# Graph transformer layer with two message-passing rounds and routed experts

A Trainium2 kernel in raw Bass, and a series of changes to it. Each change is traced through the code, then its result is given.

Each message-passing round splits the edge chunks into gathered chunks, whose source rows Pool fetches by indirect DMA, and dense chunks, for which an adjacency slab is built. For 810 dense chunks, DVE's `lo_hot` and ACT's `moving` fill ring slots in `build`, PE multiplies them in `build_chunk`, and DVE's `add_chunk` adds the product into the slab. For gathered steps, DVE's `half_hots` writes masks into `hots`, and PE's `gathered` multiplies them with the rows in `gath`; `all_rows` then closes the layer with an edge list whose masks `hot` lie in the same `hots`. Semaphore counts (`s_lo`, `s_mv`, `s_bmm`, `s_bev`, `s_hm`, `s_hu`) order the engines, with `CREDIT` and `BLD` as offsets for the slots that are free at the start. The later phases mix in attention, route rows to experts and normalise the result.

## The inputs

The reference program's inputs, by name, type and shape:

~~~text
x: float32 [6250, 256]
src: int32 [200000]
dst: int32 [200000]
edge_weight: float32 [200000]
L0_gnn_W1: float32 [256, 256]
L0_gnn_W2: float32 [256, 256]
L0_mix_wq: float32 [256, 256]
L0_mix_wk: float32 [256, 256]
L0_mix_wv: float32 [256, 256]
L0_mix_wo: float32 [256, 256]
L0_mix_bo: float32 [256]
L0_mix_ln_k_g: float32 [64]
L0_mix_ln_k_b: float32 [64]
L0_mix_ln_v_g: float32 [64]
L0_mix_ln_v_b: float32 [64]
L0_ffn_gate_w: float32 [256, 16]
L0_ffn_gate_b: float32 [16]
L0_ffn_w1: float32 [16, 256, 512]
L0_ffn_b1: float32 [16, 512]
L0_ffn_w2: float32 [16, 512, 256]
L0_ffn_b2: float32 [16, 256]
L0_ffn_gamma: float32 [256]
L0_ffn_beta: float32 [256]
~~~

## The kernel

This version passes the check below. Parts that the changes do not touch are left out, as marked.

~~~python
from contextlib import ExitStack
import concourse.bass as bass
from concourse import mybir
F32 = mybir.dt.float32
I32 = mybir.dt.int32
ALU = mybir.AluOpType
ACT = mybir.ActivationFunctionType
AX = mybir.AxisListType
P = 128
N = 6250
D = 256
E = 200000
T = -(-N // P)
NP = T * P
HD = 64
H2 = 2 * D // HD
X = 16
FF = 512
ST = (2 * NP) // P + X - 1
NO_SLOT = 1 << 20
RW = D + 4
NONE = 2 * NP
EPS = 1e-5
REG = NP + P
CT = 7
NC = T // CT
assert NC * CT == T and T % 2 == 1 and ST % 2 == 1
QT = 4
QK = 6
Q = P // QT
UG = QT * QK
GU = 32
HK = 3
HB = 3
STEPS = GU * QK
NU = 27
KB = 30
LR = 10
MR = 10
W = 7
WT = W * T
C0 = GU * UG
DC = NU * KB
NCH = C0 + DC + 6
EP = NCH * P
CG = 1
DG = NCH // 2
RING = 5
SLOTS = RING * QT
BLD = 3
CREDIT = 12
AHEAD = 4
EARLY = 2
FAR = 1.0e6
FG = 4
FR = NCH // FG
FSTEPS = 2 * (FR * T + 1)
MMP = 99
MMC = NCH // MMP
assert EP >= E and 2 * DG == NCH and MMP * MMC == NCH and FR * FG == NCH
KV = 2
KVT = (T - 1) // KV
assert KV * KVT + 1 == T and KVT + 2 < NU
assert KB % LR == 0 and KB % 5 == 0 and QK % HK == 0 and FG * P <= HB * HK * P
class Links:
    def __init__(self, eng, sem):
        self.eng, self.sem, self.at, self.n = eng, sem, 0, 0
    def link(self, ins):
        ins.then_inc(self.sem, 1)
        self.n += 1
        self.eng.wait_ge(self.sem, self.at + self.n)
    def post(self, ins):
        ins.then_inc(self.sem, 1)
        self.n += 1
    def until(self, back):
        self.eng.wait_ge(self.sem, self.at + (self.n - back))
    def turn(self, i, per):
        self.at = self.base + i * per
        self.n = 0
    def enter(self):
        self.base = self.at + self.n
    def leave(self, turns, per):
        assert self.n == per, self.n
        self.at, self.n = self.base + turns * per, 0
def in_pairs(eng, half, tile):
    for b in range(2):
        tile(b, b, 0, False)
    with eng.Fori(1, half) as j:
        for b in range(2):
            tile(j * 2 + b, b, j, False)
    tile(half * 2, 0, half, True)
# ... lines 92 to 99 left out
def wait_from(eng, sem, value):
    if not isinstance(value, int) or value > 0:
        eng.wait_ge(sem, value)
def cols(a, start, n):
    return a[:, start:start + n] if isinstance(start, int) else a[:, bass.ds(start, n)]
def gps_layer(nc, x, src_t, dst_t, dst_g, wt_t, w1t, gw2, wq, wkv_t, wo_t, bo, kv_g, kv_b,
              gate_w, gate_b, w1, b1_t, w2, b2, gamma, beta, out):
    with ExitStack() as ctx:
        def sb(name, shape, dt=F32):
            return ctx.enter_context(nc.sbuf_tensor(name, shape, dt))
        def sem(name):
            return ctx.enter_context(nc.semaphore(name))
        def dram(name, shape, dt=F32):
            return nc.dram_tensor(name, shape, dt, kind="Internal").ap()
        sums = ctx.enter_context(nc.psum_tensor("sums", [P, 1024], F32))
        bank = [sums[:, 0:512], sums[:, 512:1024]]
        bank += [ctx.enter_context(nc.psum_tensor(f"bank{n}", [P, 512], F32))[:] for n in range(2, 8)]
        bld, app, plg, pld = [bank[2], bank[3], bank[5]], bank[4], bank[6], bank[7]
        kvt, kvm, kvs = bank[2], bank[3], bank[5]
        xn_d = dram("xn_d", [NP, D])
        h1_d = dram("h1_d", [NP, D])
        slab_d = dram("slab_d", [NU * P, T * P])
        sched_d = dram("sched_d", [NCH, 2], I32)
        ys_d = dram("ys_d", [X * REG + (X - 1) * P, RW])
        eo_d = dram("eo_d", [2 * NP, D])
        t0s = sb("t0s", [P, T * D])
        t1s = sb("t1s", [P, T * RW])
        pa = sb("pa", [P, T * P + SLOTS * D])
        build = sb("build", [P, LR * P + MR * WT + WT])
        l1tab = sb("l1tab", [P, 3 * DC])
        srcs = sb("srcs", [P, C0], I32)
        dstf = sb("dstf", [P, C0])
        wts = sb("wts", [P, NCH])
        mnmx = sb("mnmx", [MMP, MMC, 2], I32)
        fst = sb("fst", [1, FR + 2], I32)
        ftm = sb("ftm", [1, FR + 1], I32)
        fcol = sb("fcol", [1, FR + 1], I32)
        flo = sb("flo", [1, 2], I32)
        t0_i = sb("t0_i", [P, GU + NU], I32)
        drow = sb("drow", [P, 2, GU + NU])
        hots = sb("hots", [P, HB * HK * P])
        hot = [hots[:, k * P:(k + 1) * P] for k in range(FG)]
        hoth = [hots[:, b * HK * P:(b + 1) * HK * P].rearrange("p (k j q) -> p k j q", k=HK, q=Q) for b in range(HB)]
        hotp = [[sb(f"hotp{k}{h}", [P, P]) for h in range(2)] for k in range(2)]
        ob = [sb(f"ob{k}", [P, D]) for k in range(2)]
# ... lines 145 to 151 left out
        ones = sb("ones", [P, P])
        iota_n = sb("iota_n", [P, P])
        tcol0 = sb("tcol0", [P, T + 1])
        tok = sb("tok", [P, T])
        zero = sb("zero", [P, 1])
        w12 = sb("w12", [P, 2, D])
        scr = sb("scr", [P, 32])
        scr_p = sb("scr_p", [P, 1])
        st_b = sb("st_b", [P, CT, 6])
        mva = sb("mva", [P, T, 2])
        sda = sb("sda", [P, T])
        rsa = sb("rsa", [P, T])
        nba = sb("nba", [P, T])
        dkg = sb("dkg", [P, GU * QT])
        dkr = sb("dkr", [P, GU * QT])
        dk0 = sb("dk0", [P, GU + NU])
        reg = sb("reg", [P, 6])
        slab = pa[:, 0:T * P]
        slab3 = slab.rearrange("p (s q) -> p s q", q=P)
        gath = [pa[:, T * P + k * D:T * P + (k + 1) * D] for k in range(SLOTS)]
        lohot = [build[:, k * P:(k + 1) * P] for k in range(LR)]
        mvs = [build[:, LR * P + k * WT:LR * P + (k + 1) * WT] for k in range(MR)]
        iotaw = build[:, LR * P + MR * WT:]
        lo = l1tab[:, 0:DC]
        nkey = l1tab[:, DC:2 * DC]
        off = l1tab[:, 2 * DC:3 * DC].bitcast(I32)
        dgr = build[0:MMP, 0:MMC * P].bitcast(I32).rearrange("p (c e) -> p c e", e=P)
        w1t_s = build[:, 2560:3072].rearrange("p (a n) -> p a n", a=2)
        gw2_s = build[:, 3072:3584].rearrange("p (a n) -> p a n", a=2)
        dsti = t1s[:, 0:NCH].bitcast(I32)
        srcd = t1s[:, NCH:NCH + DC].bitcast(I32)
        g0 = T * P
        ext = pa[:, g0:g0 + 2 * NCH].bitcast(I32).rearrange("p (c m) -> p c m", m=2)
        bp = pa[:, g0 + 3200:g0 + 3200 + DC]
        src_i = pa[:, g0 + 4040:g0 + 4040 + DC].bitcast(I32)
        exc = build[:, 0:DC]
        dtmp = build[:, 850:850 + NU]
        gmx = build[:, 900:900 + GU * QT]
# ... lines 190 to 211 left out
        XR = 4
        YR = 2 * CT
# ... lines 214 to 221 left out
        def batch(k, n=1):
            a = build[:, 1284 + k * CT * X:1284 + (k + n) * CT * X]
            return a.rearrange("p (k q e) -> p k q e", k=n, e=X) if n > 1 else a.rearrange("p (q e) -> p q e", e=X)
        lgs = batch(0, 2)
        ne = batch(2)
# ... lines 227 to 233 left out
        posf = build[:, 2434:2434 + 2 * CT].rearrange("p (q k) -> p q k", k=2)
        iota_x = iota_n[:, 0:X]
        eoff = build[:, 2448:2464]
        fr = [build[:, 2464 + 4 * b:2468 + 4 * b] for b in range(XR)]
# ... lines 238 to 253 left out
        FS = 8
# ... lines 255 to 267 left out
        pairs = build[0:1, 3856:3857].bitcast(I32)
        s_wt = sem("s_wt"); s_wl = sem("s_wl"); s_pool = sem("s_pool"); s_pc = sem("s_pc"); s_dve = sem("s_dve")
        s_x = [sem(f"s_x{c}") for c in range(NC)]; s_xv = sem("s_xv"); s_xs = sem("s_xs"); s_xr = sem("s_xr")
        s_xn = sem("s_xn"); s_xst = sem("s_xst"); s_dst = sem("s_dst")
        s_sch = sem("s_sch"); s_sch_st = sem("s_sch_st"); s_sch_ld = sem("s_sch_ld"); s_tab = sem("s_tab")
        s_w = sem("s_w"); s_wc = sem("s_wc")
        s_lo = sem("s_lo"); s_mv = sem("s_mv"); s_mt = sem("s_mt"); s_bmm = sem("s_bmm"); s_bev = sem("s_bev")
        s_z = sem("s_z"); s_ap = sem("s_ap"); s_t1z = sem("s_t1z")
        s_obg = sem("s_obg"); s_hpg = sem("s_hpg"); s_plg = sem("s_plg"); s_pag = sem("s_pag")
# ... lines 277 to 297 left out
        def tile_of(step, shift):
            return nc.s_assert_within(step + shift, 0, T - 1,
                                      skip_runtime_bounds_check_because="it is a tile number")
        def first_row(eng):
            return (eng.value_load(flo[0:1, 0:1], min_val=0, max_val=FR),
                    eng.value_load(flo[0:1, 1:2], min_val=1, max_val=FR + 1))
        def row_of(first, j):
            return nc.s_assert_within(first + j, 0, FR, skip_runtime_bounds_check_because="the rows end with the last")
        def row_steps(eng, r):
            return (eng.value_load(cols(fst, r, 1), min_val=0, max_val=FSTEPS),
                    eng.value_load(cols(fst, r + 1, 1), min_val=1, max_val=FSTEPS))
        def total(eng):
            return eng.value_load(fst[0:1, FR + 1:FR + 2], min_val=1, max_val=FSTEPS)
        def window_of(eng, q):
            return eng.value_load(t0_i[0:1, q:q + 1], min_val=0, max_val=T - 2)
        SLOT1 = (("m", 4), ("m", 11), ("m", 18), ("m", 25), ("p", 0), ("p", 2), ("p", 4), ("p", 5))
        SLOT2 = (("p", 0), ("p", 1), ("p", 2), ("p", 3), ("p", 4), ("p", 5), ("p", 6), ("p", 3))
        def steps_at(i, where, n, layer):
            first, after = STEPS * i // NU, STEPS * (i + 1) // NU
            slots = sorted((SLOT2 if layer else SLOT1)[:after - first])
            return [first + k for k, slot in enumerate(slots) if slot == (where, n)]
        def kv_of(i):
            return KV if i < KVT else 1 if i == KVT else 0
        def rows(t, i):
            return t[i * P:(i + 1) * P, :] if isinstance(i, int) else t[bass.ds(i * P, P), :]
        def plane(p):
            return slab[:, p * CT * P:(p + 1) * CT * P]
# ... lines 325 to 331 left out
        def tails(eng, half):
            for e in range(half, X, 2):
                end = eng.value_load(ends[0:1, e:e + 1], min_val=e * REG, max_val=e * REG + NP)
                eng.dma_start(ys_d[bass.ds(end, P), :], blank).then_inc(s_zs, 16)
        def half_of(eng):
            return eng.value_load(pairs[0:1, 0:1], min_val=NP // P - 1, max_val=ST // 2 - 1) + 1
        def expert(eng, i):
            return eng.value_load(cols(eid, i, 1), min_val=0, max_val=X)
        def new_expert(eng, e, ready, load):
            eng.nop(nofuse=True)
            with eng.If(e < X):
                load(nc.s_assert_within(e, 0, X - 1, skip_runtime_bounds_check_because="just compared"))
            with eng.Else():
                eng.sem_inc(ready, 32)
        def w1_load(eng, e, b):
            def load(e):
                eng.dma_start(we1[b], w1[bass.ds(e, 1), :, :].rearrange("o (a p) f -> p (o a) f", p=P)
                              ).then_inc(s_e_w1[b], 16)
                eng.dma_start(be1[b], b1_t[bass.ds(e, 1), :, :].rearrange("o p a -> p (o a)")
                              ).then_inc(s_e_w1[b], 16)
            new_expert(eng, e, s_e_w1[b], load)
        def w2_load(eng, e, b):
            def load(e):
                eng.dma_start(we2[b], w2[bass.ds(e, 1), :, :].rearrange("o (a p) f -> p (o a) f", p=P)
                              ).then_inc(s_e_w2[b], 16)
                eng.dma_start(be2[b], b2[bass.ds(e, 1), :].rearrange("o d -> (o d)").partition_broadcast(P)
                              ).then_inc(s_e_w2[b], 16)
# ... lines 359 to 361 left out
        def _(sp):
            sp.dma_start(dgr, dst_g.rearrange("g c e -> (g c) e").rearrange("(p c) e -> p c e", p=MMP)).then_inc(s_sch_ld, 16)
            def block_rows(t, c):
                return t[c * (CT * P):(c + 1) * (CT * P), :].rearrange("(q p) d -> p q d", p=P)
            def block_sb(t, c):
                return t[:, c * (CT * D):(c + 1) * (CT * D)].rearrange("p (q d) -> p q d", d=D)
# ... lines 368 to 377 left out
            for i in range(NU):
                sp.wait_ge(s_bev, i * KB + KB + BLD)
                for p in range(CT):
                    sp.dma_start(rows(slab_d, i)[:, p * CT * P:(p + 1) * CT * P], plane(p)).then_inc(s_slab[p], 16)
# ... lines 382 to 386 left out
            def xn_load(u, b):
                sp.dma_start(xno[b], rows(xn_d, u)).then_inc(s_m_ld[b], 16)
            def slab_load(i, p):
                sp.dma_start(plane(p), rows(slab_d, i)[:, p * CT * P:(p + 1) * CT * P]).then_inc(s_slab[p], 16)
# ... lines 391 to 429 left out
            def slot_row(i):
                return sp.value_load(cols(erow, i, 1), min_val=0, max_val=X * REG + (X - 2) * P)
            def y_load(row, b):
                sp.dma_start(ys[b], ys_d[bass.ds(row, P), :]).then_inc(s_e_x[b], 16)
# ... lines 434 to 448 left out
            def f_load(i, b, n):
                wait_from(sp, s_f_out, i - (FS - 1))
                sp.dma_start(cr[b][:, D:3 * D].rearrange("p (k d) -> p k d", k=2),
                             rows(ekn, i)).then_inc(s_f_ld[b], 16)
# ... lines 453 to 456 left out
        def _(pool):
            pool.iota(iota_n[:], [[1, P]], base=0, channel_multiplier=0,
                      allow_small_or_imprecise_dtypes=True).then_inc(s_pool, 1)
            pool.iota(tcol0[:], [[P, T + 1]], base=0, channel_multiplier=0,
                      allow_small_or_imprecise_dtypes=True).then_inc(s_pool, 1)
            pool.iota(tok[:], [[P, T]], base=0, channel_multiplier=1,
                      allow_small_or_imprecise_dtypes=True).then_inc(s_pool, 1)
            pool.iota(iotaw.rearrange("p (s w) -> p s w", w=W), [[1, T], [T, W]], base=0, channel_multiplier=0,
                      allow_small_or_imprecise_dtypes=True).then_inc(s_pool, 1)
            pool.iota(fcol[:], [[FG, FR + 1]], base=0, channel_multiplier=0).then_inc(s_pool, 1)
            pool.memset(ident[:], 0.0).then_inc(s_pc, 1)
            pool.memset(tri[:], 0.0).then_inc(s_pc, 1)
            pool.memset(ones[:], 1.0).then_inc(s_pool, 1)
            pool.memset(zero[:], 0.0).then_inc(s_pool, 1)
            pool.wait_ge(s_pc, 2)
            pool.affine_select(out=ident[:], in_=ident[:], compare_op=ALU.not_equal, fill=1.0, base=0,
                               pattern=[[-1, P]], channel_multiplier=1).then_inc(s_pool, 1)
            pool.affine_select(out=tri[:], in_=tri[:], compare_op=ALU.is_ge, fill=1.0, base=0,
                               pattern=[[-1, P]], channel_multiplier=1).then_inc(s_pool, 1)
            pool.memset(slab, 0.0).then_inc(s_z, CT)
            pool.memset(t1s[:, NCH + DC:T * D], 0.0).then_inc(s_t1z, 1)
            pool.wait_ge(s_tab, 1)
            pool.memset(t1s[:, 0:NCH + DC], 0.0).then_inc(s_t1z, 1)
            pool.wait_ge(s_xst, 16 * NC)
            def gathers(s, layer, table):
# ... lines 482 to 488 left out
            def all_rows(layer, table):
                first, n_rows = first_row(pool)
                steps = total(pool)
                pool.wait_ge(s_hu, STEPS * (layer + 1))
                with pool.Fori(0, n_rows) as j:
                    r = row_of(first, j)
                    before, _ = row_steps(pool, r)
                    pool.wait_ge(s_fe, before + steps + 1 if layer else before + 1)
                    pool.nop(nofuse=True)
                    at = pool.value_load(cols(fcol, r, 1), min_val=0, max_val=NCH - FG)
                    for to, given in ((fsrc, src_t), (fdst, dst_t), (fwt, wt_t)):
                        pool.dma_start(to[:], cols(given, at, FG)).then_inc(s_fi, 16)
                    pool.wait_ge(s_fi, (n_rows + j + 1 if layer else j + 1) * 48)
                    pool.nop(nofuse=True)
                    for k in range(FG):
                        pool.indirect_dma_start(gath[k], None, table,
                                                bass.IndirectOffsetOnAxis(ap=fsrc[:, k:k + 1], axis=0)
                                                ).then_inc(s_fg, 16)
                pool.wait_ge(s_fg, (n_rows + n_rows if layer else n_rows) * (16 * FG))
                pool.nop(nofuse=True)
            for s in range(STEPS):
                gathers(s, 0, xn_d)
            all_rows(0, xn_d)
            pool.wait_ge(s_h1, 16 * NC)
            for s in range(STEPS):
                gathers(s, 1, h1_d)
            all_rows(1, h1_d)
            def keep(u):
                pool.wait_ge(s_d_x1, u + 1)
                pool.tensor_tensor(t0s[:, u * D:(u + 1) * D], x1s[u % XR], bet, ALU.add).then_inc(s_kept, 1)
# ... lines 519 to 534 left out
            def e_scatter(i, b, n, last):
                pool.wait_ge(s_e_ev, i + 1)
                pool.nop(nofuse=True)
                pool.indirect_dma_start(eo_d, bass.IndirectOffsetOnAxis(ap=eplc[b][:], axis=0), eo[b], None,
                                        bounds_check=NONE - 1, oob_is_err=False).then_inc(s_e_st[b], 16)
# ... lines 540 to 550 left out
        def _(act):
            for to, given in early:
                act.dma_start(to, given).then_inc(s_wt, 16)
            def norm_block(c):
                act.wait_ge(s_xr, c + 1)
                for t in range(c * CT, (c + 1) * CT):
                    a = t0s[:, t * D:(t + 1) * D]
                    ins = act.activation(a, a, ACT.Identity, bias=nba[:, t:t + 1], scale=rsa[:, t:t + 1])
                ins.then_inc(s_xn, 1)
            act.wait_ge(s_wt, 16 * len(early))
            act.activation(dstf[:], dsti[:, 0:C0], ACT.Copy).then_inc(s_dst, 1)
            for c in range(NC):
                act.wait_ge(s_xv, c + 1)
# ... lines 564 to 567 left out
            norm_block(NC - 1)
            def moving(c):
                a = mvs[c % MR]
                act.wait_ge(s_bmm, c - MR + 1 + CREDIT)
                act.activation(a, iotaw, ACT.Abs, bias=nkey[:, c:c + 1]).then_inc(s_mt, 1)
                act.wait_ge(s_mt, c + 1)
                act.activation(a, a, ACT.Relu, bias=ones[:, 0:1], scale=-1.0).then_inc(s_mv, 1)
            def blanks(i, p):
                act.wait_ge(s_ap, i * CT + p + 1)
                act.wait_ge(s_slab[p], i * 16 + 16)
                act.activation(plane(p), zero[:].broadcast_to([P, CT * P]), ACT.Copy).then_inc(s_z, 1)
            def takes(steps, layer):
                for s in steps:
                    if s % QK == QK - 1:
                        u = s // QK
                        g = GU * layer + u
                        act.wait_ge(s_hu, STEPS * layer + s + 1)
                        wait_from(act, s_plg, g)
                        act.nop(nofuse=True)
                        act.activation(ob[0][:], bank[u % 2][:, 0:D], ACT.Copy).then_inc(s_obg, 1)
            def take_dense(i, layer):
                d = NU * layer + i
                act.wait_ge(s_ap, d * CT + CT)
                wait_from(act, s_pld, d)
                act.nop(nofuse=True)
                act.activation(ob[1][:], app[:, 0:D], ACT.Copy).then_inc(s_obd, 1)
            act.wait_ge(s_pool, 9)
            act.wait_ge(s_tab, 1)
            for c in range(MR):
                moving(c)
            for i in range(NU):
                for m in range(KB):
                    if m + MR < KB:
                        moving(i * KB + m + MR)
                    takes(steps_at(i, "m", m, 0), 0)
                for p in range(CT):
                    if i < NU - 1:
                        for m in range(p * EARLY, min(MR, (p + 1) * EARLY)):
                            moving(i * KB + KB + m)
                        blanks(i, p)
                    takes(steps_at(i, "p", p, 0), 0)
                take_dense(i, 0)
            def turned(u):
                act.wait_ge(s_m_tp, u + 1)
                act.nop(nofuse=True)
                act.activation(xT, kvt[:, 0:D].rearrange("p (a q) -> p a q", a=2), ACT.Copy).then_inc(s_m_xT, 1)
            def squares(u):
                act.wait_ge(s_m_mm, u + 1)
                act.nop(nofuse=True)
                act.activation(sq, kvm, ACT.Square).then_inc(s_m_sq, 1)
            def roots(u):
                act.wait_ge(s_m_var, u + 1)
                act.activation(r8[:, 1, :], r8[:, 0, :], ACT.Sqrt).then_inc(s_m_sd, 1)
            act.wait_ge(s_acc, 1)
# ... lines 622 to 636 left out
            def x_turned(u):
                act.wait_ge(s_d_tp, u + 1)
                if u >= 2:
                    act.wait_ge(s_d_mm, u - 1)
                act.activation(xT4[u % 2], bank[u % 2], ACT.Copy).then_inc(s_d_oT, 1)
            def root(u):
                act.wait_ge(s_d_var, u + 1)
                f = fr[u % XR]
                act.activation(f[:, 1:2], f[:, 0:1], ACT.Sqrt).then_inc(s_d_sd, 1)
# ... lines 646 to 686 left out
            def e_turned(i, b):
                act.wait_ge(s_e_tp, i + 1)
                act.activation(cols(places, i, 1), ys[b][:, D:D + 1], ACT.Copy)
                act.activation(eyT[b], bank[b][:, 0:D].rearrange("p (a q) -> p a q", a=2), ACT.Copy
                               ).then_inc(s_e_yT, 1)
# ... lines 692 to 704 left out
            def f_norm(i, b):
                act.wait_ge(s_f_r, i + 1)
                act.activation(cy[b][1], cy[b][0], ACT.Identity, bias=crs[b][:, 3:4], scale=crs[b][:, 2:3]
                               ).then_inc(s_f_ln, 1)
            def f_store(i, b):
                act.wait_ge(s_f_out, i + 1)
                act.dma_start(rows(out, i), cy[b][3]).then_inc(s_f_st[b], 16)
            in_turns(act, T, FS, f_root)
            f_norm(T - 1, (T - 1) % FS)
            f_store(T - 2, (T - 2) % FS)
            f_store(T - 1, (T - 1) % FS)
        @block.tensor
        def _(pe):
            def transpose(ps, row_tile, signal=None):
                for a in range(2):
                    ins = pe.transpose(ps[:, a * P:(a + 1) * P], row_tile[:, a * P:(a + 1) * P], ident[:])
                if signal is not None:
                    ins.then_inc(signal, 1)
            pe.wait_ge(s_wt, 16 * len(early))
            for i in range(2):
                for a in range(2):
                    ins = pe.matmul(bank[6 + i][:, 0:D], w1t_s[:, a, i * P:(i + 1) * P], gw2_s[:, a, :],
                                    start=a == 0, stop=a == 1)
            ins.then_inc(s_w, 1)
            pe.wait_ge(s_pool, 9)
            pe.wait_ge(s_tab, 1)
            def build_chunk(c):
                pe.wait_ge(s_lo, c + 1)
                pe.wait_ge(s_mv, c + 1)
                pe.wait_ge(s_bev, c + 1)
                pe.matmul(bld[c % BLD][:, 0:WT], lohot[c % LR], mvs[c % MR], start=True, stop=True
                          ).then_inc(s_bmm, 1)
            def apply(i, p, table, layer):
                d = NU * layer + i
                if p == 0 and d > 0:
                    pe.wait_ge(s_obd, d)
                if layer == 0:
                    pe.wait_ge(s_bev, i * KB + KB + BLD)
                else:
                    pe.wait_ge(s_slab[p], i * 16 + 16 * NU + 16)
                for s in range(p * CT, (p + 1) * CT):
# ... lines 746 to 748 left out
            def gathered(s, layer):
                u, k = s // QK, s % QK
                g = STEPS * layer + s
                if k == 0 and GU * layer + u >= 2:
                    pe.wait_ge(s_obg, GU * layer + u - 1)
                if k % HK == 0:
                    pe.wait_ge(s_hm, g // HK + 1)
                pe.wait_ge(s_g[g % RING], 16 * QT * (g // RING + 1))
                for j in range(QT):
                    ins = pe.matmul(bank[u % 2][j * Q:(j + 1) * Q, 0:D], hoth[g // HK % HB][:, k % HK, j, :],
                                    gath[g % RING * QT + j], start=k == 0, stop=k == QK - 1)
                ins.then_inc(s_hu, 1)
# ... lines 761 to 776 left out
            def all_gathered(steps, layer):
                for s in steps:
                    gathered(s, layer)
                    if s % QK == 1 and s > QK:
                        place_gathered(s // QK - 1, layer)
            def all_rows(layer):
                first, n_rows = first_row(pe)
                steps = total(pe)
                with pe.Fori(0, n_rows) as j:
                    r = row_of(first, j)
                    before, after = row_steps(pe, r)
                    pe.wait_ge(s_fg, (n_rows + j + 1 if layer else j + 1) * (16 * FG))
                    pe.nop(nofuse=True)
                    with pe.Fori(before, after) as step:
                        pe.wait_ge(s_fo, step + steps + 1 if layer else step + 1)
                        for k in range(FG):
                            ins = pe.matmul(bank[0][:, 0:D], hot[k], gath[k], start=k == 0, stop=k == FG - 1)
                        ins.then_inc(s_fm, 1)
            for i in range(NU):
                for m in range(KB):
                    build_chunk(i * KB + m)
                    if m == 2 and i > 0:
                        place_dense(i - 1, 0)
# ... lines 800 to 806 left out
            def kv_in(u):
                h = u % KV
                pe.wait_ge(s_m_ld[h], u // KV * 16 + 16)
                transpose(kvt, xno[h], s_m_tp)
            def kv_proj(u):
                pe.wait_ge(s_m_xT, u + 1)
                for a in range(2):
                    ins = pe.matmul(kvm, xT[:, a, :], wkv[:, a, :], start=a == 0, stop=a == 1)
                ins.then_inc(s_m_mm, 1)
            def kv_sum(u):
                m = N - (T - 1) * P if u == T - 1 else P
                pe.wait_ge(s_m_kvn, u + 1)
                for p in range(2):
# ... lines 820 to 825 left out
            def mix_in():
                pe.wait_ge(s_wc, 1)
                for p in range(2):
                    ins = pe.matmul(kvm[:, p * D:(p + 1) * D], kvT[:, p, :], wo_s[:, p, :], start=True, stop=True)
                ins.then_inc(s_w, 1)
# ... lines 831 to 883 left out
            def turn_y(u):
                pe.wait_ge(s_d_y, u + 1)
                if u >= 1:
                    pe.wait_ge(s_d_yT, u)
                transpose(bank[4], y3[:, u, :], s_d_yt)
# ... lines 889 to 922 left out
            def turn_rows(i, b, n):
                pe.wait_ge(s_e_x[b], n * 16 + 16)
                transpose(bank[b], ys[b], s_e_tp)
# ... lines 926 to 951 left out
        def _(dve):
# ... lines 953 to 955 left out
            def mark(signal, n=1):
                c = next(marks)
                dve.memset(scr[:, c:c + 1], 0.0).then_inc(signal, n)
# ... lines 959 to 985 left out
            dve.wait_ge(s_sch_ld, 32)
            dve.wait_ge(s_pool, 9)
            def by_unit(a):
                return a.rearrange("p (k c) -> p k c", c=KB)
            def by_run(a):
                return a.rearrange("p (k c) -> p k c", c=QK)
            def by_row(a):
                return a.rearrange("p (u j) -> p u j", j=QT)
            lows, highs = by_unit(ext[:, C0:C0 + DC, 0]), by_unit(ext[:, C0:C0 + DC, 1])
            dkd = dk0[:, GU:GU + NU]
            def per_unit(a):
                return a.unsqueeze(2).broadcast_to([P, NU, KB])
            link(dve.tensor_reduce(dkg[:], by_run(ext[:, 0:C0, 0]), AX.X, ALU.min))
            link(dve.tensor_reduce(gmx, by_run(ext[:, 0:C0, 1]), AX.X, ALU.max))
            link(dve.tensor_reduce(dk0[:, 0:GU], by_row(dkg[:]), AX.X, ALU.min))
            link(dve.tensor_reduce(umx, by_row(gmx), AX.X, ALU.max))
            link(dve.tensor_reduce(dkd, lows, AX.X, ALU.min))
            link(dve.tensor_tensor(gwd, gmx, dkg[:], ALU.subtract))
            link(dve.tensor_tensor(umx, umx, dk0[:, 0:GU], ALU.subtract))
            link(dve.tensor_reduce(reg[:, 0:1], gwd, AX.X, ALU.max))
            link(dve.tensor_reduce(reg[:, 2:3], umx, AX.X, ALU.max))
            link(dve.tensor_scalar(dkd, dkd, float(NP - P), None, ALU.min))
            link(dve.tensor_scalar(dtmp, dkd, float(P - W), None, ALU.add))
            link(dve.tensor_tensor(by_unit(bp), lows, per_unit(dtmp), ALU.min))
            link(dve.tensor_tensor(by_unit(off), by_unit(bp), per_unit(dkd), ALU.subtract))
            link(dve.tensor_tensor(by_unit(exc), highs, by_unit(bp), ALU.subtract))
            link(dve.tensor_reduce(reg[:, 1:2], exc, AX.X, ALU.max))
# ... lines 1013 to 1020 left out
            link(dve.tensor_scalar(dkr[:], dkg[:], reg[:, 4:5], None, ALU.add))
            link(dve.tensor_tensor(exc, dsti[:, C0:C0 + DC], bp, ALU.subtract))
            link(dve.tensor_scalar(src_i, srcd, 7, None, ALU.arith_shift_right))
            link(dve.scalar_tensor_tensor(out=exc, in0=exc, scalar=float(T), in1=src_i, op0=ALU.mult, op1=ALU.add))
            link(dve.tensor_scalar(exc, exc, 1.0, reg[:, 2:3], ALU.add, ALU.mult))
            link(dve.tensor_scalar(nkey, exc, 1.0, None, ALU.add))
            link(dve.tensor_scalar(src_i, srcd, P - 1, None, ALU.bitwise_and))
            link(dve.tensor_copy(lo, src_i))
            link(dve.tensor_copy(t0_i[:], dk0[:]))
            link(dve.tensor_scalar(t0_i[:], t0_i[:], 7, None, ALU.arith_shift_right))
            link(dve.tensor_scalar(t0_i[:], t0_i[:], float(T - 2), None, ALU.min))
            for j in range(QT):
                a = slice(j * Q, (j + 1) * Q)
# ... lines 1034 to 1041 left out
            ext_rows = ext[0:1, :, :].rearrange("o (g c) m -> o g c m", c=FG)
            link(dve.tensor_reduce(gmn[:, 0, :], ext_rows[:, :, :, 0], AX.X, ALU.min))
            link(dve.tensor_reduce(gmn[:, 1, :], ext_rows[:, :, :, 1], AX.X, ALU.max))
            link(dve.tensor_scalar(gmn, gmn, 7, None, ALU.arith_shift_right))
# ... lines 1046 to 1049 left out
            link(dve.memset(one_row, 1.0))
            link(dve.tensor_tensor_scan(cum, one_row, cnt, 0.0, ALU.mult, ALU.add))
            link(dve.tensor_scalar(fcol[:], fcol[:], float(NCH - FG), None, ALU.min))
            link(dve.memset(fst[:, 0:1], 0.0))
            link(dve.tensor_copy(fst[:, 1:FR + 2], cum))
            link(dve.memset(ftm[:, FR:FR + 1], 0.0))
            link(dve.tensor_copy(ftm[:, 0:FR], gmn[:, 0, :]))
            link(dve.tensor_scalar(flo[:, 0:1], reg[0:1, 1:2], float(FR), None, ALU.mult))
            link(dve.tensor_scalar(flo[:, 1:2], reg[0:1, 3:4], float(FR), 1.0, ALU.mult, ALU.add))
            dve.wait_ge(s_w, 1)
            for i in range(2):
                link(dve.tensor_copy(w12[:, i, :], bank[6 + i][:, 0:D]))
            mark(s_tab)
            dve.wait_ge(s_tab, 1)
            def lo_hot(c):
                dve.wait_ge(s_bmm, c - LR + 1 + CREDIT)
                dve.tensor_scalar(lohot[c % LR], iota_n[:], lo[:, c:c + 1], wts[:, C0 + c:C0 + c + 1],
                                  ALU.is_equal, ALU.mult).then_inc(s_lo, 1)
            def offsets(c):
                return nc.values_load_multi_w_load_instructions(
                    off[0:1, c:c + KB], engines=[mybir.EngineType.DVE], min_val=0, max_val=P - W,
                    skip_runtime_bounds_check_because="it is bounded by the subtraction from the span's end")[1]
            def add_chunk(c, at):
                if c % KB == 0:
                    dve.wait_ge(s_z, c // KB * CT + CT)
                dve.wait_ge(s_bmm, c + 1 + CREDIT)
                dve.wait_ge(s_bev, c + BLD)
                part = slab3[:, :, bass.ds(at, W)]
                dve.tensor_tensor(part, bld[c % BLD][:, 0:WT].rearrange("p (s w) -> p s w", w=W), part, ALU.add
                                  ).then_inc(s_bev, 1)
            def half_hots(g):
                if g >= HB:
                    dve.wait_ge(s_hu, HK * (g - HB) + HK)
                u, half = g // 2 % GU, g % 2
                n = u * UG
                if half == 0:
                    wait_from(dve, s_hm, g - 2)
                    dve.tensor_tensor(by_run(drel[u % 2][:]), by_run(dstf[:, n:n + UG]),
                                      dkr[:, u * QT:(u + 1) * QT].unsqueeze(2).broadcast_to([P, QT, QK]), ALU.subtract
                                      ).then_inc(s_dr, 1)
                    dve.wait_ge(s_dr, g // 2 + 1)
                def over_hots(a):
                    return by_run(a).rearrange("p j k -> p k j")[:, half * HK:(half + 1) * HK, :].unsqueeze(3
                           ).broadcast_to([P, HK, QT, Q])
                row = iota_n[:, 0:Q].unsqueeze(1).unsqueeze(1).broadcast_to([P, HK, QT, Q])
                to = hoth[g % HB]
                dve.tensor_tensor(to, row, over_hots(drel[u % 2][:]), ALU.is_equal).then_inc(s_he, 1)
                dve.wait_ge(s_he, g + 1)
                dve.tensor_tensor(to, to, over_hots(wts[:, n:n + UG]), ALU.mult).then_inc(s_hm, 1)
            def place_hots(k, q, n, s_pl, s_hp):
                wait_from(dve, s_pl, n)
                for h in range(2):
                    dve.tensor_scalar(hotp[k][h][:], iota_n[:], drow[:, h, q:q + 1], None, ALU.is_equal).then_inc(s_hp, 1)
            added = [0, 0]
            def place_add(k, q, table):
                t = window_of(dve, q)
                dve.wait_ge((s_plg, s_pld)[k], added[k] + 1)
                wait_from(dve, s_pag, added[0])
                wait_from(dve, s_pad, added[1])
                dve.nop(nofuse=True)
                a = table[:, bass.ds(t * D, 2 * D)]
                dve.tensor_tensor(a, (plg, pld)[k], a, ALU.add).then_inc((s_pag, s_pad)[k], 1)
                added[k] += 1
            def gathered_hots(u, layer):
                place_hots(0, u, GU * layer + u, s_plg, s_hpg)
            def dense_hots(i, layer):
                place_hots(1, GU + i, NU * layer + i, s_pld, s_hpd)
            def all_gathered(steps, layer, table):
                for s in steps:
                    if (s + AHEAD) % HK == 0 and s + AHEAD < STEPS:
                        half_hots((STEPS * layer + s + AHEAD) // HK)
                    if s % QK == 3:
                        gathered_hots(s // QK, layer)
                    if s % QK == 2 and s > QK:
                        place_add(0, s // QK - 1, table)
            def all_rows(layer, table):
                first, n_rows = first_row(dve)
                steps = total(dve)
                dve.wait_ge(s_hu, (layer + 1) * STEPS)
                dve.wait_ge(s_pag, (layer + 1) * GU)
                dve.wait_ge(s_pad, (layer + 1) * NU)
                with dve.Fori(0, n_rows) as j:
                    r = row_of(first, j)
                    dve.wait_ge(s_fi, (n_rows + j + 1 if layer else j + 1) * 48)
                    before, after = row_steps(dve, r)
                    low = dve.value_load(cols(ftm, r, 1), min_val=0, max_val=T - 1)
                    with dve.Fori(before, after) as step:
                        n = step + steps if layer else step
                        t = tile_of(step, low - before)
                        dve.wait_ge(s_fe, n + 1)
                        dve.tensor_scalar(drelf[:], fdst[:], tcol0[:, bass.ds(t, 1)], None,
                                          ALU.subtract).then_inc(s_fd, 1)
                        dve.wait_ge(s_fd, n + 1)
                        for k in range(FG):
                            ins = dve.tensor_scalar(hot[k], iota_n[:], drelf[:, k:k + 1], fwt[:, k:k + 1],
                                                    ALU.is_equal, ALU.mult)
                        ins.then_inc(s_fo, 1)
                        dve.wait_ge(s_fm, n + 1)
                        a = table[:, bass.ds(t * D, D)]
                        dve.scalar_tensor_tensor(out=a, in0=bank[0][:, 0:D], scalar=reg[:, 3:4], in1=a,
                                                 op0=ALU.mult, op1=ALU.add).then_inc(s_fe, 1)
            half_hots(0)
            half_hots(1)
            for c in range(LR):
                lo_hot(c)
            dve.wait_ge(s_t1z, 2)
            for i in range(NU):
                at = offsets(i * KB)
                for m in range(KB):
                    c = i * KB + m
                    add_chunk(c, at[m])
                    if m + LR < KB:
                        lo_hot(c + LR)
                    if m == 6 and i > 0:
                        place_add(1, GU + i - 1, t1s)
                    if m == 20:
                        dense_hots(i, 0)
                    all_gathered(steps_at(i, "m", m, 0), 0, t1s)
                for p in range(CT):
                    all_gathered(steps_at(i, "p", p, 0), 0, t1s)
                    if i < NU - 1:
                        for m in range(p * EARLY, min(LR, (p + 1) * EARLY)):
                            lo_hot(i * KB + KB + m)
            place_add(0, GU - 1, t1s)
            place_add(1, GU + NU - 1, t1s)
            all_rows(0, t1s)
            mark(s_acc)
            for k in range(2):
                half_hots(STEPS // HK + k)
            dve.wait_ge(s_ap, CT * NU)
            link(dve.memset(t0s[:], 0.0))
            dve.wait_ge(s_wl, 16 * len(late))
            wv = wkv.rearrange("p a (h c) -> p (a h) c", c=HD)
            link(dve.tensor_reduce(hsum, wv, AX.X, ALU.add))
            link(dve.tensor_scalar(hsum, hsum, 1.0 / HD, None, ALU.mult))
            dve.tensor_tensor(wv, wv, hsum.unsqueeze(2).broadcast_to([P, 2 * H2, HD]), ALU.subtract
                              ).then_inc(s_wkv, 1)
            def kv_vars(u):
                dve.wait_ge(s_m_sq, u + 1)
                dve.tensor_reduce(r8[:, 0, :], sq.rearrange("p (h c) -> p h c", c=HD), AX.X, ALU.add
                                  ).then_inc(s_m_r, 1)
                dve.wait_ge(s_m_r, u * 5 + 1)
                dve.tensor_scalar(r8[:, 0, :], r8[:, 0, :], 1.0 / HD, EPS, ALU.mult, ALU.add).then_inc(s_m_var, 1)
            def kv_norm(u):
# ... lines 1194 to 1213 left out
            def mix_mid():
                dve.wait_ge(s_w, 2)
                link(dve.tensor_copy(t1.rearrange("p a n -> p (a n)"), kvm))
                mark(s_wc)
            def mix_out():
                dve.wait_ge(s_w, 3)
                link(dve.tensor_copy(mixm.rearrange("p a n -> p (a n)"), kvt))
                mark(s_wc)
# ... lines 1222 to 1272 left out
            def over_tiles(a):
                return a.unsqueeze(1).broadcast_to([P, CT, X])
            def over_experts(a):
                return a.unsqueeze(2).broadcast_to([P, CT, X])
# ... lines 1277 to 1396 left out
def kernel(**inputs):
# ... lines 1398 to 1400 left out
    def pad(a, value):
        return np.concatenate([np.asarray(a), np.full((EP - E,), value, np.asarray(a).dtype)])
    def columns(a):
        return np.ascontiguousarray(a.reshape(NCH, P).T)
# ... lines 1405 to 1431 left out
    for name, a in arrays.items():
        a = np.ascontiguousarray(a)
        given[f"in_{name}"] = a
        args.append(nc.dram_tensor(f"in_{name}", a.shape, mybir.dt.from_np(a.dtype), kind="ExternalInput").ap())
    args.append(nc.dram_tensor("out_rows", (NP, D), F32, kind="ExternalOutput").ap())
# ... lines 1437 to 1440 left out
~~~

## The check

Each version is built for the chip and then run in the instruction-level simulator with its race detector on. The run must end, and the outputs must be finite and agree with the reference within bounds. A version can fail by a data race (a PSUM bank conflict among them), a semaphore race, a deadlock, NaN or inf, wrong values, a read of memory that it has not written, or a refusal by the build. The simulator fills memory that was never written with NaN and refuses most reads of bytes that still belong to an earlier tile.

## Change 1, to the kernel above

This one passes the check and is taken as given; some later changes start from it.

~~~diff
--- before.py
+++ after.py
@@ -1062,9 +1062,10 @@
             mark(s_tab)
             dve.wait_ge(s_tab, 1)
             def lo_hot(c):
-                dve.wait_ge(s_bmm, c - LR + 1 + CREDIT)
-                dve.tensor_scalar(lohot[c % LR], iota_n[:], lo[:, c:c + 1], wts[:, C0 + c:C0 + c + 1],
-                                  ALU.is_equal, ALU.mult).then_inc(s_lo, 1)
+                if c < DC:
+                    dve.wait_ge(s_bmm, c - LR + 1 + CREDIT)
+                    dve.tensor_scalar(lohot[c % LR], iota_n[:], lo[:, c:c + 1], wts[:, C0 + c:C0 + c + 1],
+                                      ALU.is_equal, ALU.mult).then_inc(s_lo, 1)
             def offsets(c):
                 return nc.values_load_multi_w_load_instructions(
                     off[0:1, c:c + KB], engines=[mybir.EngineType.DVE], min_val=0, max_val=P - W,
~~~

## Change 2, on top of change 1

~~~diff
--- before.py
+++ after.py
@@ -36,7 +36,7 @@
 NU = 27
 KB = 30
 LR = 10
-MR = 10
+MR = 7
 W = 7
 WT = W * T
 C0 = GU * UG
@@ -50,7 +50,6 @@
 BLD = 3
 CREDIT = 12
 AHEAD = 4
-EARLY = 2
 FAR = 1.0e6
 FG = 4
 FR = NCH // FG
@@ -125,7 +124,7 @@
         t0s = sb("t0s", [P, T * D])
         t1s = sb("t1s", [P, T * RW])
         pa = sb("pa", [P, T * P + SLOTS * D])
-        build = sb("build", [P, LR * P + MR * WT + WT])
+        build = sb("build", [P, 4024])
         l1tab = sb("l1tab", [P, 3 * DC])
         srcs = sb("srcs", [P, C0], I32)
         dstf = sb("dstf", [P, C0])
@@ -170,8 +169,8 @@
         slab3 = slab.rearrange("p (s q) -> p s q", q=P)
         gath = [pa[:, T * P + k * D:T * P + (k + 1) * D] for k in range(SLOTS)]
         lohot = [build[:, k * P:(k + 1) * P] for k in range(LR)]
-        mvs = [build[:, LR * P + k * WT:LR * P + (k + 1) * WT] for k in range(MR)]
-        iotaw = build[:, LR * P + MR * WT:]
+        mvs = [build[:, 1280 + k * WT:1280 + (k + 1) * WT] for k in range(MR)]
+        iotaw = build[:, 3681:3681 + WT]
         lo = l1tab[:, 0:DC]
         nkey = l1tab[:, DC:2 * DC]
         off = l1tab[:, 2 * DC:3 * DC].bitcast(I32)
@@ -597,13 +596,11 @@
                 moving(c)
             for i in range(NU):
                 for m in range(KB):
-                    if m + MR < KB:
+                    if i * KB + m + MR < DC:
                         moving(i * KB + m + MR)
                     takes(steps_at(i, "m", m, 0), 0)
                 for p in range(CT):
                     if i < NU - 1:
-                        for m in range(p * EARLY, min(MR, (p + 1) * EARLY)):
-                            moving(i * KB + KB + m)
                         blanks(i, p)
                     takes(steps_at(i, "p", p, 0), 0)
                 take_dense(i, 0)
@@ -1068,7 +1065,7 @@
                                       ALU.is_equal, ALU.mult).then_inc(s_lo, 1)
             def offsets(c):
                 return nc.values_load_multi_w_load_instructions(
-                    off[0:1, c:c + KB], engines=[mybir.EngineType.DVE], min_val=0, max_val=P - W,
+                    off[0:1, c:c + 5], engines=[mybir.EngineType.DVE], min_val=0, max_val=P - W,
                     skip_runtime_bounds_check_because="it is bounded by the subtraction from the span's end")[1]
             def add_chunk(c, at):
                 if c % KB == 0:
@@ -1079,6 +1076,8 @@
                 dve.tensor_tensor(part, bld[c % BLD][:, 0:WT].rearrange("p (s w) -> p s w", w=W), part, ALU.add
                                   ).then_inc(s_bev, 1)
             def half_hots(g):
+                if g >= 2 * GU * 2:
+                    return
                 if g >= HB:
                     dve.wait_ge(s_hu, HK * (g - HB) + HK)
                 u, half = g // 2 % GU, g % 2
@@ -1117,8 +1116,9 @@
                 place_hots(1, GU + i, NU * layer + i, s_pld, s_hpd)
             def all_gathered(steps, layer, table):
                 for s in steps:
-                    if (s + AHEAD) % HK == 0 and s + AHEAD < STEPS:
-                        half_hots((STEPS * layer + s + AHEAD) // HK)
+                    g = STEPS * layer + s + AHEAD
+                    if g % HK == 0:
+                        half_hots(g // HK)
                     if s % QK == 3:
                         gathered_hots(s // QK, layer)
                     if s % QK == 2 and s > QK:
@@ -1153,14 +1153,15 @@
             half_hots(1)
             for c in range(LR):
                 lo_hot(c)
+            at = offsets(0)
             dve.wait_ge(s_t1z, 2)
             for i in range(NU):
-                at = offsets(i * KB)
                 for m in range(KB):
                     c = i * KB + m
-                    add_chunk(c, at[m])
-                    if m + LR < KB:
-                        lo_hot(c + LR)
+                    if m % 5 == 0:
+                        now, at = at, offsets(c + 5) if c + 5 < DC else None
+                    add_chunk(c, now[m % 5])
+                    lo_hot(c + LR)
                     if m == 6 and i > 0:
                         place_add(1, GU + i - 1, t1s)
                     if m == 20:
@@ -1168,15 +1169,10 @@
                     all_gathered(steps_at(i, "m", m, 0), 0, t1s)
                 for p in range(CT):
                     all_gathered(steps_at(i, "p", p, 0), 0, t1s)
-                    if i < NU - 1:
-                        for m in range(p * EARLY, min(LR, (p + 1) * EARLY)):
-                            lo_hot(i * KB + KB + m)
             place_add(0, GU - 1, t1s)
             place_add(1, GU + NU - 1, t1s)
             all_rows(0, t1s)
             mark(s_acc)
-            for k in range(2):
-                half_hots(STEPS // HK + k)
             dve.wait_ge(s_ap, CT * NU)
             link(dve.memset(t0s[:], 0.0))
             dve.wait_ge(s_wl, 16 * len(late))
~~~

Chunk operands run ahead across units, `mvs` shrinks to seven slots in a smaller `build`, offsets load five at a time, and `half_hots` for the second layer is issued inside the first layer's loop. Two things are to be checked: whether `iotaw` and `mvs` share no live columns of `build`, and whether masks in `hoth` built before `all_rows(0, t1s)` stay intact in `hots` until `gathered` reads them.

`WT` is 7 * 49 = 343, so the seven slots of `mvs` cover columns 1280 to 3681 of `build`, and `iotaw` covers 3681 to 4024, the end of the new size. `moving` starts only after `s_tab`. The two views are disjoint.

`hots` has 1152 columns: `hoth[1]` is 384 to 768 and `hot[3]` is 384 to 512, the masks `hoth[1][:, 0]`. At s = 188 of layer 0, g is 192, so `half_hots(64)` fills `hoth[1]` and brings `s_hm` to 65. DVE then runs `all_rows(0, t1s)`. Its row count has `1.0` added, and `FSTEPS` counts, for each layer, one step beyond `FR * T`, so `hot[0]` to `hot[3]` are written, which replaces the masks of step 192.

Layer 1 next builds `half_hots(66)`, at s = 2, so nothing restores them. `gathered(0, 1)` finds its wait for `s_hm` at 65 already met. Its rows come from `h1_d`, gathered after Pool's `all_rows(0, xn_d)` and `s_h1`. It multiplies them by edge-list masks, so the second layer's sums for its first unit are wrong.

Verdict: it gives wrong values.

Result: the version gave wrong values.

~~~text
output 0 (6250, 256): relative error 5.063e-02 (under 2e-2 is asked for); farthest at (1, 63): 1.5624189376831055 for 43.86442947387695
~~~

## Change 3, to the kernel above

~~~diff
--- before.py
+++ after.py
@@ -170,8 +170,8 @@
         slab3 = slab.rearrange("p (s q) -> p s q", q=P)
         gath = [pa[:, T * P + k * D:T * P + (k + 1) * D] for k in range(SLOTS)]
         lohot = [build[:, k * P:(k + 1) * P] for k in range(LR)]
-        mvs = [build[:, LR * P + k * WT:LR * P + (k + 1) * WT] for k in range(MR)]
-        iotaw = build[:, LR * P + MR * WT:]
+        mvs = [build[:, 1280 + k * WT:1280 + (k + 1) * WT] for k in range(MR)]
+        iotaw = build[:, 3681:3681 + WT]
         lo = l1tab[:, 0:DC]
         nkey = l1tab[:, DC:2 * DC]
         off = l1tab[:, 2 * DC:3 * DC].bitcast(I32)
~~~

The slots of `mvs` now start at the literal column 1280 and `iotaw` takes the `WT` columns from 3681, while `MR` and the size of `build` stay as they were. Two things are to be checked: whether all `MR` slots of `mvs` are disjoint from `iotaw`, and whether schedule scratch in `build` leaves the values `pool.iota` wrote to `iotaw` intact until `moving` reads them.

`MR` is still 10 and `WT` is 343. Slot 7 of `mvs` starts at 1280 + 7 * 343 = 3681 and ends at 4024, which is exactly `iotaw`; slots 8 and 9 follow up to 4710. The slots are therefore not disjoint from `iotaw`.

The printed schedule views end lower: `dgr` at 2048, `gmx` at 1028, `gw2_s` at 3584. They leave Pool's iota alone, and ACT waits for `s_pool` and `s_tab` before reading it. The damage comes from `moving` itself. `moving(7)` runs `ACT.Abs` in place on `iotaw`, waits for `s_mt` at 8, and rewrites the same columns with `ACT.Relu`, which raises `s_mv`.

`moving(8)` then waits only for `s_bmm` at 8 - 10 + 1 + 12 = 11, a value that the credit of 12 already meets, and reads `iotaw`. The last ACT completion waited for is the `Abs` of chunk 7, so this read races with that chunk's `Relu`. A second fault follows: even in order, chunk 8 would read chunk 7's clipped ramp, which a chip would suffer too. The race is met first because outputs are compared only at the end.

Verdict: it fails with a data race.

Result: the version failed with a data race.

~~~text
RaceCondition: Single-core race (core 0)
READ(build) without proper synchronization with prior op WRITE(build) which is Activation instruction #79, but this READ is only synchronized with Activation instructions through #78.
Prior Instruction I-7638 : ACT Activation wait:S[s_mt]>=8 out=[dt.float32@build_set+3681:[[5053, 128], [1, 343]]] in=[dt.float32@build_set+3681:[[5053, 128], [1, 343]], dt.float32@ones_set:[[128, 128], [1, 1]], -1, 0] func=ActivationFunctionType.Relu  update:S[s_mv]++1
Current Instruction I-7640 : ACT Activation wait:S[s_bmm]>=11 out=[dt.float32@build_set+4024:[[5053, 128], [1, 343]]] in=[dt.float32@build_set+3681:[[5053, 128], [1, 343]], dt.float32@l1tab_set+818:[[2430, 128], [1, 1]], 1, 0] func=ActivationFunctionType.Abs  update:S[s_mt]++1
~~~

## Change 4, on top of change 1

~~~diff
--- before.py
+++ after.py
@@ -50,7 +50,6 @@
 BLD = 3
 CREDIT = 12
 AHEAD = 4
-EARLY = 2
 FAR = 1.0e6
 FG = 4
 FR = NCH // FG
@@ -602,8 +601,6 @@
                     takes(steps_at(i, "m", m, 0), 0)
                 for p in range(CT):
                     if i < NU - 1:
-                        for m in range(p * EARLY, min(MR, (p + 1) * EARLY)):
-                            moving(i * KB + KB + m)
                         blanks(i, p)
                     takes(steps_at(i, "p", p, 0), 0)
                 take_dense(i, 0)
@@ -1159,8 +1156,7 @@
                 for m in range(KB):
                     c = i * KB + m
                     add_chunk(c, at[m])
-                    if m + LR < KB:
-                        lo_hot(c + LR)
+                    lo_hot(c + LR)
                     if m == 6 and i > 0:
                         place_add(1, GU + i - 1, t1s)
                     if m == 20:
@@ -1168,9 +1164,6 @@
                     all_gathered(steps_at(i, "m", m, 0), 0, t1s)
                 for p in range(CT):
                     all_gathered(steps_at(i, "p", p, 0), 0, t1s)
-                    if i < NU - 1:
-                        for m in range(p * EARLY, min(LR, (p + 1) * EARLY)):
-                            lo_hot(i * KB + KB + m)
             place_add(0, GU - 1, t1s)
             place_add(1, GU + NU - 1, t1s)
             all_rows(0, t1s)
~~~

`EARLY` and both loops that prepared the next unit's first operands are removed, and `lo_hot(c + LR)` is now called for every chunk. Two things are to be checked: whether each `lohot` slot's previous matmul is complete, by `s_bmm`, before `lo_hot` rewrites it across a unit's edge, and whether `moving` is still called once, in order, for every chunk whose `s_mv` count `build_chunk` awaits.

`lo_hot(c)` waits for `s_bmm` at c - 10 + 1 + 12 = c + 3. Less the credit of 12, that is c - 9 matmuls, the last of them chunk c - 10, which used the same slot. The calls now run 0 to 9, then 10 to 809 without a gap, and the guard drops the rest. The `lohot` side holds across the edge.

`moving` still stands under `if m + MR < KB:`. The opening loop gives chunks 0 to 9, unit 0 gives 10 to 29, and unit 1 starts at 30 + 0 + 10 = 40. With the early loop gone, chunks 30 to 39 are never prepared, and `s_mv` stands at 30.

PE's `build_chunk(30)` waits for `s_mv` at 31. ACT, at `moving(40)`, waits for `s_bmm` at 40 - 10 + 1 + 12 = 43, but 30 matmuls on the credit of 12 make 42. DVE's `add_chunk(30)` waits for 43 as well. PE needs ACT and ACT needs PE, so neither moves. A second fault lies behind it: `moving(40)` would wait for `s_mt` at 41 when its own `Abs` makes 31.

Verdict: it deadlocks.

Result: the version deadlocked.

~~~text
DeadlockException: Deadlock detected!
simulate(): machine quiescent with 17 timeline(s) still parked — deadlock:
  core 0 I-12539: parked on SemWait { wait: SyncWait { sync_type: semaphore, id: 125, ant_name: Some("s_mv"), wait_mode: sem_ge_imm, wait_value: Some(31), wait_reg: None }, receive_overhead_ns: 12 }
  core 0 I-1739: parked on SemWait { wait: SyncWait { sync_type: semaphore, id: 155, ant_name: Some("s_hu"), wait_mode: sem_ge_imm, wait_value: Some(8), wait_reg: None }, receive_overhead_ns: 8 }
  core 0 I-23832: parked on SemWait { wait: SyncWait { sync_type: semaphore, id: 127, ant_name: Some("s_bmm"), wait_mode: sem_ge_imm, wait_value: Some(43), wait_reg: None }, receive_overhead_ns: 11 }
[cut]
~~~

## Change 5, on top of change 1

~~~diff
--- before.py
+++ after.py
@@ -36,7 +36,7 @@
 NU = 27
 KB = 30
 LR = 10
-MR = 10
+MR = 7
 W = 7
 WT = W * T
 C0 = GU * UG
@@ -50,7 +50,6 @@
 BLD = 3
 CREDIT = 12
 AHEAD = 4
-EARLY = 2
 FAR = 1.0e6
 FG = 4
 FR = NCH // FG
@@ -125,7 +124,7 @@
         t0s = sb("t0s", [P, T * D])
         t1s = sb("t1s", [P, T * RW])
         pa = sb("pa", [P, T * P + SLOTS * D])
-        build = sb("build", [P, LR * P + MR * WT + WT])
+        build = sb("build", [P, 4024])
         l1tab = sb("l1tab", [P, 3 * DC])
         srcs = sb("srcs", [P, C0], I32)
         dstf = sb("dstf", [P, C0])
@@ -170,8 +169,8 @@
         slab3 = slab.rearrange("p (s q) -> p s q", q=P)
         gath = [pa[:, T * P + k * D:T * P + (k + 1) * D] for k in range(SLOTS)]
         lohot = [build[:, k * P:(k + 1) * P] for k in range(LR)]
-        mvs = [build[:, LR * P + k * WT:LR * P + (k + 1) * WT] for k in range(MR)]
-        iotaw = build[:, LR * P + MR * WT:]
+        mvs = [build[:, 1280 + k * WT:1280 + (k + 1) * WT] for k in range(MR)]
+        iotaw = build[:, 3681:3681 + WT]
         lo = l1tab[:, 0:DC]
         nkey = l1tab[:, DC:2 * DC]
         off = l1tab[:, 2 * DC:3 * DC].bitcast(I32)
@@ -591,19 +590,17 @@
                 wait_from(act, s_pld, d)
                 act.nop(nofuse=True)
                 act.activation(ob[1][:], app[:, 0:D], ACT.Copy).then_inc(s_obd, 1)
-            act.wait_ge(s_pool, 9)
+            act.wait_ge(s_pool, 8)
             act.wait_ge(s_tab, 1)
             for c in range(MR):
                 moving(c)
             for i in range(NU):
                 for m in range(KB):
-                    if m + MR < KB:
+                    if i * KB + m + MR < DC:
                         moving(i * KB + m + MR)
                     takes(steps_at(i, "m", m, 0), 0)
                 for p in range(CT):
                     if i < NU - 1:
-                        for m in range(p * EARLY, min(MR, (p + 1) * EARLY)):
-                            moving(i * KB + KB + m)
                         blanks(i, p)
                     takes(steps_at(i, "p", p, 0), 0)
                 take_dense(i, 0)
@@ -726,7 +723,7 @@
                     ins = pe.matmul(bank[6 + i][:, 0:D], w1t_s[:, a, i * P:(i + 1) * P], gw2_s[:, a, :],
                                     start=a == 0, stop=a == 1)
             ins.then_inc(s_w, 1)
-            pe.wait_ge(s_pool, 9)
+            pe.wait_ge(s_pool, 8)
             pe.wait_ge(s_tab, 1)
             def build_chunk(c):
                 pe.wait_ge(s_lo, c + 1)
@@ -1068,7 +1065,7 @@
                                       ALU.is_equal, ALU.mult).then_inc(s_lo, 1)
             def offsets(c):
                 return nc.values_load_multi_w_load_instructions(
-                    off[0:1, c:c + KB], engines=[mybir.EngineType.DVE], min_val=0, max_val=P - W,
+                    off[0:1, c:c + 5], engines=[mybir.EngineType.DVE], min_val=0, max_val=P - W,
                     skip_runtime_bounds_check_because="it is bounded by the subtraction from the span's end")[1]
             def add_chunk(c, at):
                 if c % KB == 0:
@@ -1153,14 +1150,15 @@
             half_hots(1)
             for c in range(LR):
                 lo_hot(c)
+            at = offsets(0)
             dve.wait_ge(s_t1z, 2)
             for i in range(NU):
-                at = offsets(i * KB)
                 for m in range(KB):
                     c = i * KB + m
-                    add_chunk(c, at[m])
-                    if m + LR < KB:
-                        lo_hot(c + LR)
+                    if m % 5 == 0:
+                        now, at = at, offsets(c + 5) if c + 5 < DC else None
+                    add_chunk(c, now[m % 5])
+                    lo_hot(c + LR)
                     if m == 6 and i > 0:
                         place_add(1, GU + i - 1, t1s)
                     if m == 20:
@@ -1168,9 +1166,6 @@
                     all_gathered(steps_at(i, "m", m, 0), 0, t1s)
                 for p in range(CT):
                     all_gathered(steps_at(i, "p", p, 0), 0, t1s)
-                    if i < NU - 1:
-                        for m in range(p * EARLY, min(LR, (p + 1) * EARLY)):
-                            lo_hot(i * KB + KB + m)
             place_add(0, GU - 1, t1s)
             place_add(1, GU + NU - 1, t1s)
             all_rows(0, t1s)
~~~

`MR` becomes seven in a `build` of 4024 columns, `lo_hot` and `moving` run across units, offsets load in fives, and two `s_pool` waits drop to 8. Two things are to be checked: whether all Pool-written constants that `act` and `pe` read are ordered before those reads with `s_pool` at 8, and whether `mvs`, `iotaw` and the other views of `build` never overlap while live.

Pool raises `s_pool` nine times: five iotas, `ones`, `zero`, `ident` and `tri`. A wait for 8 leaves one uncounted. On both `act` and `pe`, however, the next line is `wait_ge(s_tab, 1)`, and DVE's `mark(s_tab)` comes after `dve.wait_ge(s_pool, 9)`. Nothing stands between the two waits, so later reads of `iotaw`, `ones`, `zero` and `ident` are ordered behind all nine.

In `build`, `lohot` covers 0 to 1280, `mvs` 1280 to 3681 and `iotaw` 3681 to 4024. `w1t_s` and `gw2_s` share columns with `mvs`, but DVE waits for `s_w` from the matmuls that read them before `s_tab`, and `moving` starts after it. The schedule views `exc`, `dtmp` and `gmx` come before that mark on DVE itself, and what DVE writes to `build` after its loop comes behind `add_chunk(809)`, which waits for the last matmul. `moving(c)` waits for `s_bmm` at c + 6, which less the credit covers chunk c - 7, the slot's last user; `lo_hot(c)` covers c - 10.

The calls reach every chunk 0 to 809 once, in order. `offsets` loads groups starting at 0, 5, up to 805, and `KB % 5 == 0` makes `now[m % 5]` belong to chunk c. Every count awaited is produced.

Verdict: it passes the check.

Result: the version passed the check.

## Change 6, on top of change 1

~~~diff
--- before.py
+++ after.py
@@ -50,7 +50,6 @@
 BLD = 3
 CREDIT = 12
 AHEAD = 4
-EARLY = 2
 FAR = 1.0e6
 FG = 4
 FR = NCH // FG
@@ -597,13 +596,11 @@
                 moving(c)
             for i in range(NU):
                 for m in range(KB):
-                    if m + MR < KB:
+                    if i * KB + m + MR < DC:
                         moving(i * KB + m + MR)
                     takes(steps_at(i, "m", m, 0), 0)
                 for p in range(CT):
                     if i < NU - 1:
-                        for m in range(p * EARLY, min(MR, (p + 1) * EARLY)):
-                            moving(i * KB + KB + m)
                         blanks(i, p)
                     takes(steps_at(i, "p", p, 0), 0)
                 take_dense(i, 0)
@@ -1168,9 +1165,6 @@
                     all_gathered(steps_at(i, "m", m, 0), 0, t1s)
                 for p in range(CT):
                     all_gathered(steps_at(i, "p", p, 0), 0, t1s)
-                    if i < NU - 1:
-                        for m in range(p * EARLY, min(LR, (p + 1) * EARLY)):
-                            lo_hot(i * KB + KB + m)
             place_add(0, GU - 1, t1s)
             place_add(1, GU + NU - 1, t1s)
             all_rows(0, t1s)
~~~

`EARLY` and both loops that prepared the next unit's first operands are removed, and the guard on `moving` now compares the chunk number with `DC`. Two things are to be checked: whether `lo_hot` is still called for every chunk whose `s_lo` count `build_chunk` awaits, and whether `moving`, run across a unit's edge, rewrites an `mvs` slot only after the matmul that read it.

`lo_hot` is called for chunks 0 to 9 before the loop and then under `if m + LR < KB:`. Unit 0 gives 10 to 29, and unit 1 begins with `lo_hot(40)`. The deleted loop was the one that made 30 to 39, so `s_lo` stops at 30 while `build_chunk(30)` waits for 31.

`moving` runs 0 to 9 and then `i * KB + m + MR` up to 809 without a gap. Its wait, `s_bmm` at c - 10 + 1 + 12, less the credit of 12 covers the matmul of chunk c - 10, the slot's previous reader. That place holds: chunks 30 to 39 have their `mvs` operand.

The circle is between PE and DVE. PE stops at `pe.wait_ge(s_lo, c + 1)` for chunk 30, with 30 matmuls done, so `s_bmm` is 12 + 30 = 42. DVE enters unit 1 with `add_chunk(30)`, which waits for `s_bmm` at 30 + 1 + 12 = 43 and stands before any further `lo_hot`. ACT stops too, at `moving(40)`, which needs 43. No engine left can raise `s_lo` or `s_bmm`.

Verdict: it deadlocks.

Result: the version deadlocked.

~~~text
DeadlockException: Deadlock detected!
simulate(): machine quiescent with 17 timeline(s) still parked — deadlock:
  core 0 I-13579: parked on SemWait { wait: SyncWait { sync_type: semaphore, id: 124, ant_name: Some("s_lo"), wait_mode: sem_ge_imm, wait_value: Some(31), wait_reg: None }, receive_overhead_ns: 12 }
  core 0 I-1739: parked on SemWait { wait: SyncWait { sync_type: semaphore, id: 155, ant_name: Some("s_hu"), wait_mode: sem_ge_imm, wait_value: Some(8), wait_reg: None }, receive_overhead_ns: 8 }
  core 0 I-24852: parked on SemWait { wait: SyncWait { sync_type: semaphore, id: 127, ant_name: Some("s_bmm"), wait_mode: sem_ge_imm, wait_value: Some(43), wait_reg: None }, receive_overhead_ns: 11 }
[cut]
~~~
